# A change to a kernel

A Trainium2 kernel in raw Bass. Each change is traced through the code before it is run; then its result is given, and at the end why.

## The inputs

From the reference program:

~~~python
kernel_name = 'mk_seq_postln_d1_jaxref_r8_59e7ca'
~~~

The reference program's inputs, by name, type and shape:

~~~text
L0_attn_x: float32 [32, 256, 128]
L0_attn_W_in: float32 [512, 128]
L0_attn_conv_w: float32 [256, 1, 4]
L0_attn_conv_b: float32 [256]
L0_attn_W_x: float32 [33, 256]
L0_attn_A_log: float32 [256, 16]
L0_attn_D_param: float32 [256]
L0_attn_W_dt: float32 [256, 1]
L0_attn_b_dt: float32 [256]
L0_attn_W_out: float32 [128, 256]
L0_ffn_w1_w: float32 [512, 128]
L0_ffn_w1_s: float32 [512]
L0_ffn_w2_w: float32 [512, 128]
L0_ffn_w2_s: float32 [512]
L0_ffn_h1_w: float32 [512, 512]
L0_ffn_h1_s: float32 [512]
L0_ffn_h2_w: float32 [512, 512]
L0_ffn_h2_s: float32 [512]
L0_ffn_w3_w: float32 [128, 512]
L0_ffn_w3_s: float32 [128]
~~~

## The kernel

This version passes the check below. Parts that the changes do not touch are left out, as marked.

~~~python
from contextlib import ExitStack
import numpy as np
import concourse.bass as bass
from concourse import mybir
F32 = mybir.dt.float32
ALU = mybir.AluOpType
ACT = mybir.ActivationFunctionType
P = 128
SEQS, SEQ, DM = 32, 256, 128
DI, NS, TAPS = 256, 16, 4
NC = DI // P
HID = 512
NH = HID // P
TB = 512
NT = TB // P
PER = TB // SEQ
NB = SEQS * SEQ // TB
SN, SD = 8, 16
NG = NS // SN
GT = 4
GROUPS = NG * DI // SD // GT
TILES = GROUPS * GT
STEPS = TILES // 2
HALF = STEPS // NC
PARITIES = 2
LOADS = NC * PARITIES
SLOTS = 3
DA_RING = 8
H_PAIRS = 4
P_PAIRS = 4
AHEAD = 6
EPS = 1e-5
CW, CB, DP, WD, BD = 0, 4, 5, 6, 7
CHP = 8
def states_of(k):
    return (0, 0, 1, 1, 1, 1, 0, 0)[k]
def build(nc, xT, xtok, win, wx, chp, alog, cwrow, sel, wout, w1, w2, h1, h2, w3, scales, w3s, ident_in, out):
    with ExitStack() as ctx:
        def sb(name, shape, dt=F32):
            return ctx.enter_context(nc.sbuf_tensor(name, shape, dt))
        def ps(name, shape):
            return ctx.enter_context(nc.psum_tensor(name, shape, F32))
        def sem(name):
            return ctx.enter_context(nc.semaphore(name))
        win_sb = sb("win_sb", [P, 2 * DI])
# ... lines 46 to 54 left out
        sc_sb = sb("sc_sb", [P, 4, NH])
        negA = sb("negA", [P, TILES])
        sel_sb = sb("sel_sb", [P, PARITIES, 2 * SD])
        diagD = sb("diagD", [P, NC, P])
        ident = sb("ident", [P, P])
        mhalf, eps = sb("mhalf", [P, NT]), sb("eps", [P, NT])
        xT_sb = sb("xT_sb", [P, TB])
        xtok_sb = sb("xtok_sb", [P, NT, DM])
        conv = sb("conv", [P, NC, TB])
        xs = sb("xs", [P, 2, NC, TB])
# ... lines 65 to 67 left out
        dts = sb("dts", [P, NC, TB])
        xds = sb("xds", [P, NC, TB])
        brep = sb("brep", [P, NG, TB])
        crep = sb("crep", [P, 2, NG, TB])
        dtr = sb("dtr", [P, SLOTS, GT, TB])
        xdr = sb("xdr", [P, SLOTS, GT, TB])
        dA = sb("dA", [P, DA_RING, TB])
# ... lines 75 to 90 left out
        scr_rows = nc.dram_tensor("scr_rows", [2, 2 * NS, TB], F32, kind="Internal").ap()
        scr_dt = nc.dram_tensor("scr_dt", [2, NC, PARITIES, SD, GT, TB], F32, kind="Internal").ap()
        scr_xd = nc.dram_tensor("scr_xd", [2, NC, PARITIES, SD, GT, TB], F32, kind="Internal").ap()
        U = [ps(f"U{i}", [P, TB]) for i in range(2)]
        X = ps("X", [P, TB])
        Y = [ps(f"Y{c}", [P, TB]) for c in range(NC)]
        G = [ps(f"G{i}", [P, TB]) for i in range(3)]
        s_win, s_chp, s_ident, s_wx, s_weights = (sem("s_win"), sem("s_chp"), sem("s_ident"), sem("s_wx"),
                                                  sem("s_weights"))
        s_alog, s_cw, s_wc1, s_sel, s_diag = sem("s_alog"), sem("s_cw"), sem("s_wc1"), sem("s_sel"), sem("s_diag")
        s_zero, s_aexp, s_aneg, s_w3s = sem("s_zero"), sem("s_aexp"), sem("s_aneg"), sem("s_w3s")
        s_pre0, s_soft0 = sem("s_pre0"), sem("s_soft0")
        s_dt0, s_xd0 = sem("s_dt0"), sem("s_xd0")
        s_xT, s_xtok = sem("s_xT"), sem("s_xtok")
        s_ip, s_conv0, s_tap, s_c1, s_xs = sem("s_ip"), sem("s_conv0"), sem("s_tap"), sem("s_c1"), sem("s_xs")
        s_conv1 = sem("s_conv1")
        s_z, s_zc, s_zs = sem("s_z"), sem("s_zc"), sem("s_zs")
        s_pr, s_rows, s_store = sem("s_pr"), sem("s_rows"), sem("s_store")
        s_b = [sem(f"s_b{g}") for g in range(NG)]
        s_c = [[sem(f"s_c{par}{g}") for g in range(NG)] for par in range(2)]
        s_dtb, s_pre, s_soft, s_dt, s_xd = sem("s_dtb"), sem("s_pre"), sem("s_soft"), sem("s_dt"), sem("s_xd")
        s_dts = [sem(f"s_dts{c}") for c in range(NC)]
        s_xds = [sem(f"s_xds{c}") for c in range(NC)]
        s_dtr = [sem(f"s_dtr{i}") for i in range(SLOTS)]
        s_xdr = [sem(f"s_xdr{i}") for i in range(SLOTS)]
        s_X, s_start = sem("s_X"), sem("s_start")
        s_dA, s_u, s_h, s_p, s_y = sem("s_dA"), sem("s_u"), sem("s_h"), sem("s_p"), sem("s_y")
        s_gate, s_op = sem("s_gate"), sem("s_op")
        s_r1, s_l1, s_rs1, s_x1, s_x1t, s_x1c = (sem("s_r1"), sem("s_l1"), sem("s_rs1"), sem("s_x1"), sem("s_x1t"),
# ... lines 120 to 125 left out
        def halves(x):
            return x.rearrange("p (s t) -> p s t", s=PER)
        def flat(x):
            return x.rearrange("p a b -> p (a b)")
        def tile_of(x, t):
            return x[:, t * P:(t + 1) * P]
        G0, G1, G2, Y0, Y1 = G[0][:], G[1][:], G[2][:], Y[0][:], Y[1][:]
        BROWS0, BDT0 = U[1][:], G2
        BROWS, BDT = G1, G2
        BZ = G2
        BOUT, BX1, BW3 = Y1, Y1, G0
        BGATE = (G2, G1, Y1, G2)
        BUP = (Y1, G2, G1, G0)
        BH1 = (G0, G1, G2, G0)
        BH2 = (G1, G2, G0, G1)
        BLAST = (U[0][:], U[1][:], X[:], Y0)
        def bank_in(b):
            return G0 if b < 2 else Y0
        def bank_c1(b):
            return G1 if b < 2 else Y0
        def rows_of(b, t):
            return scr_rows[b % 2, :, t * P:(t + 1) * P]
        def load_of(k):
            c, i = divmod(k, GROUPS // NC)
            return c, i % PARITIES, i < PARITIES
        def group_no(b, c, e):
            return LOADS * b + PARITIES * c + e
        def slot_of(b, k):
            c, e, _ = load_of(k)
            return group_no(b, c, e) % SLOTS
        def rounds(run):
            for j in range(NB + 2):
                run(j, j < NB, j + 2 < NB, j + 1 < NB, 1 <= j <= NB, j >= 2)
        block = ctx.enter_context(nc.Block())
        @block.sync
        def _(sp):
            def load_xT(b):
                sp.dma_start(xT_sb[:], xT[:, bass.ts(b, TB)]).then_inc(s_xT, 16)
            def store_rows(b, ts):
                for t in ts:
                    sp.dma_start(rows_of(b, t), rows[t * 2 * NS:(t + 1) * 2 * NS, :]).then_inc(s_store, 16)
            def spread_C(b, gs):
                for g in gs:
                    piece = scr_rows[b % 2, NS + g * SN:NS + (g + 1) * SN, :]
                    sp.dma_start(crep[:, b % 2, g, :], piece.unsqueeze(0).to_broadcast([SD, SN, TB])).then_inc(s_c[b % 2][g], 16)
            def spread_B(b, g):
                if b > 0:
                    sp.wait_ge(s_X, 3 * b - g)
                piece = scr_rows[b % 2, g * SN:(g + 1) * SN, :]
                sp.dma_start(brep[:, g, :], piece.unsqueeze(0).to_broadcast([SD, SN, TB])).then_inc(s_b[g], 16)
            def store_steps(b, c, scr, x, s_stored):
                to = scr[b % 2, c].rearrange("e d q t -> q (e d) t")
                for q in range(GT):
                    sp.dma_start(to[q], x[q * 2 * SD:(q + 1) * 2 * SD, c, :]).then_inc(s_stored[c], 16)
            def spread_steps(b, c, e, scr, o, s_o):
                slot = group_no(b, c, e) % SLOTS
                piece = scr[b % 2, c, e].rearrange("d q t -> d (q t)")
                sp.dma_start(flat(o[:, slot, :, :]), piece.unsqueeze(1).to_broadcast([SD, SN, GT * TB])).then_inc(s_o[slot], 16)
            load_xT(0)
            sp.dma_start(wc1[:], cwrow.to_broadcast([P, TAPS * P])).then_inc(s_cw, 16)
            sp.dma_start(wx_sb[:], wx.rearrange("(c p) m -> p c m", p=P)).then_inc(s_wx, 16)
            sp.dma_start(ident[:], ident_in).then_inc(s_ident, 16)
            sp.dma_start(sel_sb[:], sel).then_inc(s_sel, 16)
            sp.dma_start(sc_sb[:], scales).then_inc(s_weights, 16)
            sp.dma_start(wout_sb[:], wout.rearrange("(c p) m -> p c m", p=P)).then_inc(s_weights, 16)
            sp.wait_ge(s_rows, 1)
            store_rows(0, range(0, NT, 2))
            sp.wait_ge(s_store, 16 * NT)
            spread_B(0, 0)
            spread_C(0, (0,))
            sp.wait_ge(s_dt, 1)
            store_steps(0, 0, scr_dt, dts, s_dts)
            sp.wait_ge(s_xd, 1)
            store_steps(0, 0, scr_xd, xds, s_xds)
            sp.wait_ge(s_dts[0], 16 * GT)
            spread_steps(0, 0, 0, scr_dt, dtr, s_dtr)
            sp.wait_ge(s_xds[0], 16 * GT)
            spread_steps(0, 0, 0, scr_xd, xdr, s_xdr)
            spread_steps(0, 0, 1, scr_dt, dtr, s_dtr)
            spread_steps(0, 0, 1, scr_xd, xdr, s_xdr)
            spread_B(0, 1)
            spread_C(0, (1,))
            sp.wait_ge(s_z, 2)
            load_xT(1)
            sp.wait_ge(s_dt, 2)
            store_steps(0, 1, scr_dt, dts, s_dts)
            sp.wait_ge(s_xd, 2)
            store_steps(0, 1, scr_xd, xds, s_xds)
            sp.wait_ge(s_dts[1], 16 * GT)
            spread_steps(0, 1, 0, scr_dt, dtr, s_dtr)
            sp.wait_ge(s_xds[1], 16 * GT)
            spread_steps(0, 1, 0, scr_xd, xdr, s_xdr)
            sp.dma_start(w1_sb[:], w1).then_inc(s_weights, 16)
            sp.dma_start(w2_sb[:], w2).then_inc(s_weights, 16)
            sp.dma_start(h1_sb[:], h1.rearrange("(c p) m -> p c m", p=P)).then_inc(s_weights, 16)
            sp.dma_start(h2_sb[:], h2.rearrange("(c p) m -> p c m", p=P)).then_inc(s_weights, 16)
            sp.dma_start(w3_sb[:], w3.rearrange("(c p) m -> p c m", p=P)).then_inc(s_weights, 16)
            sp.dma_start(w3s_sb, w3s.to_broadcast([P, DM])).then_inc(s_weights, 16)
            def run(j, scan, intake, front, back, tail):
                I, A, F, T = j + 2, j + 1, j - 1, j - 2
                if scan and j > 0:
                    sp.wait_ge(s_u, TILES * j)
                    spread_steps(j, 1, 0, scr_xd, xdr, s_xdr)
                if scan:
                    sp.wait_ge(s_dA, TILES * j + 3 * GT)
                    spread_steps(j, 1, 1, scr_dt, dtr, s_dtr)
                    if back:
                        sp.wait_ge(s_r1, F + 1)
                    sp.dma_start(xtok_sb[:], xtok[bass.ts(j, TB), :].rearrange("(t p) m -> p t m", p=P)).then_inc(s_xtok, 16)
                if intake:
                    sp.wait_ge(s_c1, A + 1)
                    sp.wait_ge(s_z, 2 * A + 2)
                    load_xT(I)
                if scan:
                    sp.wait_ge(s_u, TILES * j + 3 * GT)
                    spread_steps(j, 1, 1, scr_xd, xdr, s_xdr)
                if front:
                    sp.wait_ge(s_rows, A + 1)
                    store_rows(A, range(NT))
                    sp.wait_ge(s_dt, 2 * A + 1)
                    store_steps(A, 0, scr_dt, dts, s_dts)
                    sp.wait_ge(s_xd, 2 * A + 1)
                    store_steps(A, 0, scr_xd, xds, s_xds)
                if front:
                    sp.wait_ge(s_dts[0], 16 * GT * (A + 1))
                    sp.wait_ge(s_dA, TILES * j + 4 * GT)
                    spread_steps(A, 0, 0, scr_dt, dtr, s_dtr)
                    sp.wait_ge(s_dt, 2 * A + 2)
                    store_steps(A, 1, scr_dt, dts, s_dts)
                    sp.wait_ge(s_xds[0], 16 * GT * (A + 1))
                    sp.wait_ge(s_u, TILES * j + 4 * GT)
                    spread_steps(A, 0, 0, scr_xd, xdr, s_xdr)
                    sp.wait_ge(s_xd, 2 * A + 2)
                    store_steps(A, 1, scr_xd, xds, s_xds)
                    sp.wait_ge(s_store, 16 * NT * (A + 1))
                    spread_B(A, 0)
                    spread_C(A, (0,))
                if front:
                    sp.wait_ge(s_dA, TILES * j + 7 * GT)
                    spread_steps(A, 0, 1, scr_dt, dtr, s_dtr)
                    sp.wait_ge(s_u, TILES * j + 7 * GT)
                    spread_steps(A, 0, 1, scr_xd, xdr, s_xdr)
                    spread_B(A, 1)
                    spread_C(A, (1,))
                if tail:
                    sp.wait_ge(s_yo, T + 1)
                    sp.dma_start(out[bass.ts(T, TB), :].rearrange("(t p) m -> p t m", p=P), yo[:]).then_inc(s_out, 16)
                if front:
                    sp.wait_ge(s_dts[1], 16 * GT * (A + 1))
                    sp.wait_ge(s_dA, TILES * A)
                    spread_steps(A, 1, 0, scr_dt, dtr, s_dtr)
                    sp.wait_ge(s_xds[1], 16 * GT * (A + 1))
# ... lines 278 to 280 left out
        def _(pool):
            def add_dt(b, c):
                pool.wait_ge(s_soft, 4 * b - 4 + 2 * c + 2)
                nc.gpsimd.tensor_tensor(dts[:, c, :], dts[:, c, :], soft[:, c, :], ALU.add).then_inc(s_dt, 1)
            def times_dt(b, c):
                pool.wait_ge(s_dt, 2 * b + 1 + c)
                pool.wait_ge(s_xs, 2 * b + 1 + c)
                if b > 0:
                    pool.wait_ge(s_xds[c], 16 * GT * b)
                nc.gpsimd.tensor_tensor(xds[:, c, :], dts[:, c, :], xs[:, b % 2, c, :], ALU.mult).then_inc(s_xd, 1)
            def output_term(b, v):
                g = states_of(v // 2)
                if v in (0, HALF // 2):
                    pool.wait_ge(s_c[b % 2][g], 16 * (b // 2 + 1))
                if v >= P_PAIRS or b > 0:
                    pool.wait_ge(s_y, GROUPS * b + (v - P_PAIRS) // 2 + 1)
                pool.wait_ge(s_h, TILES * b + 2 * v + 2)
                hs, qs = 2 * (v % H_PAIRS), 2 * (v % P_PAIRS)
                nc.gpsimd.tensor_tensor(pb[:, qs:qs + 2, :], hb[:, hs:hs + 2, :],
                                        crep[:, b % 2, g:g + 1, :].to_broadcast([P, 2, TB]), ALU.mult).then_inc(s_p, 1)
            def rsqrt(mv, ve, rs, s_l, s_rs, b):
                pool.wait_ge(s_l, 2 * b + 2)
                nc.gpsimd.tensor_tensor(ve[:], mv[:, :, 1], eps[:], ALU.add).then_inc(s_rs, 1)
                pool.wait_ge(s_rs, 2 * b + 1)
                nc.gpsimd.tensor_tensor(rs[:], ve[:], mhalf[:], ALU.pow).then_inc(s_rs, 1)
            def normalise(o, r, mv, ve, rs, s_l, s_rs, s_cent, s_o, b):
                rsqrt(mv, ve, rs, s_l, s_rs, b)
                nc.gpsimd.tensor_tensor(o[:], r[:], mv[:, :, 0:1].to_broadcast([P, NT, DM]), ALU.subtract).then_inc(s_cent, 1)
                pool.wait_ge(s_rs, 2 * b + 2)
                pool.wait_ge(s_cent, b + 1)
                nc.gpsimd.tensor_tensor(o[:], o[:], rs[:].unsqueeze(2).to_broadcast([P, NT, DM]), ALU.mult).then_inc(s_o, 1)
# ... lines 312 to 321 left out
            def run(j, scan, intake, front, back, tail):
                I, A, F, T = j + 2, j + 1, j - 1, j - 2
                for v in range(STEPS):
                    if v == 4 and back:
                        rF = r1[:, F % 2, :, :]
                        normalise(rF, rF, mv1, ve1, rs1, s_l1, s_rs1, s_cent1, s_x1, F)
                    if v == 13 and tail:
                        if j == NB + 1:
                            rsqrt(mv2, ve2, rs2, s_l2, s_rs2, T)
                            continue
                        normalise(yo, r2, mv2, ve2, rs2, s_l2, s_rs2, s_cent2, s_yo, T)
                    if v in (7, 8) and back:
                        for m in range(2 * (v - 7), 2 * (v - 7) + 2):
                            pool.wait_ge(s_sg, 4 * F + 1 + m)
                            pool.wait_ge(s_upc, 4 * F + 1 + m)
                            nc.gpsimd.tensor_tensor(hid[:, m, :], hid[:, m, :], up[:, m, :], ALU.mult).then_inc(s_hid, 1)
                    if v == 9 and front:
                        add_dt(A, 0)
                        times_dt(A, 0)
                    if v == 11 and front:
                        add_dt(A, 1)
                    if v == 12 and front:
                        times_dt(A, 1)
                    if scan:
                        output_term(j, v)
            rounds(run)
        @block.scalar
        def _(act):
            def decay(b, u):
                k, q = divmod(u, GT)
                c, e, fresh = load_of(k)
                slot = slot_of(b, k)
                if fresh and q == 0:
                    act.wait_ge(s_dtr[slot], 16 * (group_no(b, c, e) // SLOTS + 1))
                if u >= DA_RING or b > 0:
                    act.wait_ge(s_h, TILES * b + u - DA_RING + 1)
                nc.scalar.activation(halves(dA[:, u % DA_RING, :])[:, :, 1:SEQ], halves(dtr[:, slot, q, :])[:, :, 1:SEQ],
                                     ACT.Exp, scale=negA[:, u:u + 1]).then_inc(s_dA, 1)
            def fill_X(b, i):
                g = i % 2
                if i < 2:
                    act.wait_ge(s_b[g], 16 * (b + 1))
                if b > 0 or i > 0:
                    act.wait_ge(s_u, TILES * b + (0, 2 * GT, 6 * GT)[i])
                nc.scalar.activation(X[:], brep[:, g, :], ACT.Copy).then_inc(s_X, 1)
            def conv_first(b):
                act.wait_ge(s_ip, b + 1)
                nc.scalar.activation(conv[:, 0, :], bank_in(b), ACT.Identity, bias=chp_sb[:, 0, CB:CB + 1],
                                     scale=chp_sb[:, 0, CW + TAPS - 1:CW + TAPS]).then_inc(s_conv0, 1)
            def copy_conv(b):
                act.wait_ge(s_c1, b + 1)
                nc.scalar.activation(conv[:, 1, :], bank_c1(b), ACT.Identity, bias=chp_sb[:, 1, CB:CB + 1]).then_inc(s_conv1, 1)
            def silu_conv(b, c):
                if c == 0:
                    act.wait_ge(s_tap, 3 * b + 3)
                else:
                    act.wait_ge(s_conv1, b + 1)
                nc.scalar.activation(xs[:, b % 2, c, :], conv[:, c, :], ACT.Silu).then_inc(s_xs, 1)
            def copy_z(b, c):
                act.wait_ge(s_z, 2 * b + 1 + c)
                nc.scalar.activation(zs[:, b % 2, c, :], BZ, ACT.Copy).then_inc(s_zc, 1)
            def silu_z(b):
                act.wait_ge(s_zc, 2 * b + 2)
                z = flat(zs[:, b % 2, :, :])
                nc.scalar.activation(z, z, ACT.Silu).then_inc(s_zs, 1)
            def copy_rows(b):
                act.wait_ge(s_pr, b + 1)
                if b > 0:
                    act.wait_ge(s_store, 16 * NT * b)
                nc.scalar.activation(rows[:], (BROWS if b else BROWS0)[:, 0:P], ACT.Copy).then_inc(s_rows, 1)
# ... lines 392 to 402 left out
            def softplus_part(c, f):
                o = soft if f == ACT.Abs else dts
                nc.scalar.activation(o[:, c, :], BDT0, f, bias=chp_sb[:, c, BD:BD + 1],
                                     scale=chp_sb[:, c, WD:WD + 1]).then_inc(s_pre0, 1)
            def softplus_rest(c):
                act.wait_ge(s_pre0, 2 * c + 2)
                nc.scalar.activation(soft[:, c, :], soft[:, c, :], ACT.Exp, scale=-1.0).then_inc(s_soft0, 1)
                act.wait_ge(s_soft0, 2 * c + 1)
                nc.scalar.activation(soft[:, c, :], soft[:, c, :], ACT.Ln, bias=1.0).then_inc(s_soft0, 1)
            def gelu(o, kind, banks, s_in, s_done, b, ms):
                for m in ms:
                    act.wait_ge(s_in, 4 * b + 1 + m)
                    nc.scalar.activation(o[:, m, :], banks[m], ACT.Gelu, scale=sc_sb[:, kind, m:m + 1]).then_inc(s_done, 1)
# ... lines 416 to 436 left out
            softplus_rest(1)
            act.wait_ge(s_alog, 16)
            nc.scalar.activation(negA[:], negA[:], ACT.Exp).then_inc(s_aexp, 1)
            act.wait_ge(s_aexp, 1)
            nc.scalar.mul(negA[:], negA[:], -1.0).then_inc(s_aneg, 1)
            copy_z(0, 0)
            copy_z(0, 1)
            fill_X(0, 0)
            act.wait_ge(s_aneg, 1)
            act.wait_ge(s_zero, 3)
            for u in range(AHEAD):
                decay(0, u)
            def run(j, scan, intake, front, back, tail):
                I, A, F, T = j + 2, j + 1, j - 1, j - 2
                if j == 1:
                    act.wait_ge(s_weights, 16 * 8)
                for v in range(STEPS):
# ... lines 454 to 461 left out
                            decay(A, u - TILES)
                    if v == 3 and scan:
                        fill_X(j, 1)
                    if v == 0 and j == 0:
                        conv_first(1)
                    if v == 2 and j == 0:
                        copy_conv(1)
                    if v == 1 and tail:
                        gelu(g2, 3, BH2, s_h2, s_g2, T, (0, 1))
                    if v == 3 and front:
                        copy_z(A, 0)
                    if v == 4 and tail:
                        gelu(g2, 3, BH2, s_h2, s_g2, T, (2, 3))
                    if v == (1 if back else 4) and front:
                        silu_conv(A, 0)
                        silu_conv(A, 1)
                        act.preload_act_table_set("natural_log_exp_and_others")
# ... lines 479 to 512 left out
        def _(dve):
            def taps(b):
                for s in range(1, TAPS):
                    k = TAPS - 1 - s
                    if s == 1:
                        dve.wait_ge(s_conv0, b + 1)
                    else:
                        dve.wait_ge(s_tap, 3 * b + s - 1)
                    acc = halves(conv[:, 0, :])[:, :, s:SEQ]
                    nc.vector.scalar_tensor_tensor(out=acc, in0=halves(bank_in(b))[:, :, 0:SEQ - s],
                                                   scalar=chp_sb[:, 0, CW + k:CW + k + 1], in1=acc,
                                                   op0=ALU.mult, op1=ALU.add).then_inc(s_tap, 1)
            def gate(b, c):
                dve.wait_ge(s_y, GROUPS * b + GROUPS // NC * (c + 1))
                dve.wait_ge(s_zs, b + 1)
                if b > 0:
                    dve.wait_ge(s_op, b)
                nc.vector.tensor_tensor(gT[:, c, :], Y[c][:], zs[:, b % 2, c, :], ALU.mult).then_inc(s_gate, 1)
# ... lines 531 to 550 left out
            dve.wait_ge(s_xs, 2)
            nc.vector.tensor_tensor(xds[:, 0, :], dts[:, 0, :], xs[:, 0, 0, :], ALU.mult).then_inc(s_xd, 1)
            def run(j, scan, intake, front, back, tail):
                I, A, F, T = j + 2, j + 1, j - 1, j - 2
                for v in range(STEPS):
                    if scan:
                        k, q = divmod(2 * v, GT)
                        c, e, fresh = load_of(k)
                        slot = slot_of(j, k)
                        if fresh and q == 0:
                            dve.wait_ge(s_xdr[slot], 16 * (group_no(j, c, e) // SLOTS + 1))
                        if v in (0, 4, 12):
                            dve.wait_ge(s_X, 3 * j + 1 + (0, 4, 12).index(v))
                        for i in range(2):
                            if v > 0 or j > 0:
                                dve.wait_ge(s_h, TILES * j + 2 * v + i - 1)
                            nc.vector.tensor_tensor(U[i][:], X[:], xdr[:, slot, q + i, :], ALU.mult).then_inc(s_u, 1)
                        if v >= H_PAIRS or j > 0:
                            dve.wait_ge(s_p, STEPS * j + v - H_PAIRS + 1)
                        for i in range(2):
                            u = 2 * v + i
                            dve.wait_ge(s_dA, TILES * j + u + 1)
                            dve.wait_ge(s_u, TILES * j + u + 1)
                            nc.vector.tensor_tensor_scan(hb[:, 2 * (v % H_PAIRS) + i, :], dA[:, u % DA_RING, :], U[i][:],
                                                         0.0, ALU.mult, ALU.add).then_inc(s_h, 1)
                    if v == 1 and j == 0:
                        taps(1)
                    if v == 1 and back:
                        gate(F, 1)
                    if v == 1 and j == 1:
                        dve.wait_ge(s_weights, 16 * 8)
                        nc.vector.tensor_tensor(w3_sb[:], w3_sb[:], w3s_sb.unsqueeze(1).to_broadcast([P, NH, DM]),
                                                ALU.mult).then_inc(s_w3s, 1)
# ... lines 584 to 619 left out
        @block.tensor
        def _(pe):
            def in_proj(b):
                nc.tensor.matmul(bank_in(b), win_sb[:, 0:P], xT_sb[:], start=True, stop=True).then_inc(s_ip, 1)
            def in_conv(b):
                for s in range(TAPS):
                    last = nc.tensor.matmul(halves(bank_c1(b))[:, :, s:SEQ], wc1[:, TAPS - 1 - s, :],
                                            halves(xT_sb[:])[:, :, 0:SEQ - s], start=(s == 0), stop=(s == TAPS - 1),
                                            skip_group_check=True)
                last.then_inc(s_c1, 1)
            def z_proj(b, c):
                nc.tensor.matmul(BZ, win_sb[:, DI + c * P:DI + (c + 1) * P], xT_sb[:], start=True, stop=True).then_inc(s_z, 1)
            def rows_proj(b):
                for c in (0, 1) if b else (1, 0):
                    pe.wait_ge(s_xs, (2 * b + 1 + c) if b else 2 - c)
                    for t in range(NT):
                        quarter = slice(t * 2 * NS, (t + 1) * 2 * NS)
                        last = nc.tensor.matmul((BROWS if b else BROWS0)[quarter, 0:P], wx_sb[:, c, 0:2 * NS],
                                                tile_of(xs[:, b % 2, c, :], t), start=(c == (0 if b else 1)),
                                                stop=(c == (1 if b else 0)), skip_group_check=True,
                                                tile_position=(0, t * 2 * NS))
                last.then_inc(s_pr, 1)
            def dt_proj(b):
                for c in range(NC):
                    last = nc.tensor.matmul(BDT if b else BDT0, wx_sb[:, c, 2 * NS:2 * NS + 1].to_broadcast([P, P]),
                                            xs[:, b % 2, c, :], start=(c == 0), stop=(c == NC - 1))
                last.then_inc(s_dtb, 1)
            def start_sum(b, c):
                if b > 0:
                    pe.wait_ge(s_gate, 2 * b - 1 + c)
                pe.wait_ge(s_xs, 2 * b + 1 + c)
                nc.tensor.matmul(Y[c][:], diagD[:, c, :], xs[:, b % 2, c, :], start=True, stop=False,
                                 skip_group_check=True).then_inc(s_start, 1)
            def sum_group(b, k):
                c, e, _ = load_of(k)
                pe.wait_ge(s_p, STEPS * b + 2 * k + 2)
                for q in range(GT):
                    rows32 = slice(q * 2 * SD, (q + 1) * 2 * SD)
                    last = nc.tensor.matmul(Y[c][rows32, :], sel_sb[:, e, :], pb[:, (GT * k + q) % (2 * P_PAIRS), :],
                                            start=False, stop=(k % (GROUPS // NC) == GROUPS // NC - 1),
                                            skip_group_check=True, tile_position=(0, q * 2 * SD))
                last.then_inc(s_y, 1)
            def hidden(to, w, m, x, s_x, s_done, b):
                for k in range(NH):
                    if m == 0:
                        pe.wait_ge(s_x, 4 * b + 1 + k)
                    last = nc.tensor.matmul(to, w[:, k, m * P:(m + 1) * P], x[:, k, :], start=(k == 0), stop=(k == NH - 1))
                last.then_inc(s_done, 1)
            def gate_proj(b, m):
                nc.tensor.matmul(BGATE[m], w1_sb[:, m * P:(m + 1) * P], x1T[:], start=True, stop=True).then_inc(s_ga, 1)
            def up_proj(b, m):
                nc.tensor.matmul(BUP[m], w2_sb[:, m * P:(m + 1) * P], x1T[:], start=True, stop=True).then_inc(s_up, 1)
            def down_last(b):
                pe.wait_ge(s_g2, 4 * b + 4)
                for t in range(NT):
                    for k in range(NH):
                        last = nc.tensor.matmul(BLAST[t][:, 0:P], tile_of(g2[:, k, :], t), w3_sb[:, k, :],
                                                start=(k == 0), stop=(k == NH - 1), skip_group_check=True)
                    last.then_inc(s_w3t, 1)
            def down(b):
                pe.wait_ge(s_w3s, 1)
                pe.wait_ge(s_g2, 4 * b + 4)
                for k in range(NH):
                    for t in range(NT):
                        last = nc.tensor.matmul(tile_of(BW3, t), tile_of(g2[:, k, :], t), w3_sb[:, k, :],
                                                start=(k == 0 and t == 0), stop=(k == NH - 1), skip_group_check=True)
                last.then_inc(s_w3, 1)
            def out_proj(b):
                pe.wait_ge(s_gate, 2 * b + 2)
                for t in range(NT):
                    for c in range(NC):
                        last = nc.tensor.matmul(tile_of(BOUT, t), tile_of(gT[:, c, :], t), wout_sb[:, c, :],
                                                start=(t == 0 and c == 0), stop=(c == NC - 1), skip_group_check=True)
                last.then_inc(s_op, 1)
            def turn_x1(b):
                pe.wait_ge(s_x1, b + 1)
                for t in range(NT):
                    last = nc.tensor.transpose(tile_of(BX1, t), x1[:, b % 2, t, :], ident[:])
                last.then_inc(s_x1t, 1)
            pe.wait_ge(s_win, 16)
            pe.wait_ge(s_xT, 16)
            in_proj(0)
            pe.wait_ge(s_wc1, 1)
            in_conv(0)
            pe.wait_ge(s_wx, 16)
            rows_proj(0)
            dt_proj(0)
            pe.wait_ge(s_pre0, 4)
            z_proj(0, 0)
            pe.wait_ge(s_zc, 1)
            z_proj(0, 1)
            pe.wait_ge(s_ident, 16)
            pe.wait_ge(s_diag, NC)
            pe.wait_ge(s_sel, 16)
            def run(j, scan, intake, front, back, tail):
                I, A, F, T = j + 2, j + 1, j - 1, j - 2
                if j == 1:
                    pe.wait_ge(s_weights, 16 * 8)
                for v in range(STEPS):
                    if v == 1 and back:
                        sum_group(F, GROUPS - 1)
                    if v >= 3 and v % 2 and scan:
                        sum_group(j, (v - 3) // 2)
                    if v == 0 and j == 0:
                        pe.wait_ge(s_xT, 16 * 2)
                        pe.wait_ge(s_tap, 3)
                        in_proj(1)
                    if v == 1 and j == 0:
                        in_conv(1)
                    if v == 0 and tail and j != NB:
                        hidden(BH2[1], h2_sb, 1, g1, s_g1, s_h2, T)
                    if v == 1 and tail and j != NB:
                        hidden(BH2[2], h2_sb, 2, g1, s_g1, s_h2, T)
                    if v == 2 and scan:
                        if j > 0 and front:
                            pe.wait_ge(s_conv1, A + 1)
                        start_sum(j, 0)
                    if v == 2 and front:
                        if tail:
                            pe.wait_ge(s_g2, 4 * T + 2)
                        elif back:
# ... lines 741 to 746 left out
                    if v == 3 and tail:
                        pe.wait_ge(s_g2, 4 * T + 1)
                        hidden(BH2[3], h2_sb, 3, g1, s_g1, s_h2, T)
                    if v == 4 and front:
                        pe.wait_ge(s_zc, 2 * A + 1)
                        z_proj(A, 1)
                    if v == 4 and tail:
# ... lines 754 to 802 left out
                            pe.wait_ge(s_rows, A + 1)
                        hidden(BH1[1], h1_sb, 1, hid, s_hid, s_h1, F)
                    if v == 10 and intake:
                        pe.wait_ge(s_xT, 16 * I + 16)
                        pe.wait_ge(s_gate, 2 * j + 1)
                        in_proj(I)
                    if v == 13 and intake:
                        pe.wait_ge(s_tap, 3 * I + 3)
                        in_conv(I)
                    if v == 11 and back:
# ... lines 813 to 825 left out
def kernel(L0_attn_x, L0_attn_W_in, L0_attn_conv_w, L0_attn_conv_b, L0_attn_W_x, L0_attn_A_log, L0_attn_D_param,
# ... lines 827 to 830 left out
    def arr(a):
        return np.asarray(a)
    def chan(a, k):
        return arr(a).reshape(NC, P, k).transpose(1, 0, 2)
    x = arr(L0_attn_x).reshape(SEQS * SEQ, DM)
    chp = np.concatenate([chan(L0_attn_conv_w, TAPS), chan(L0_attn_conv_b, 1), chan(L0_attn_D_param, 1),
                          chan(L0_attn_W_dt, 1), chan(L0_attn_b_dt, 1)], axis=2)
    by_tile = arr(L0_attn_A_log).reshape(NC, GT, PARITIES, SD, NG, SN)
    alog = np.stack([by_tile[k // (GROUPS // NC), q, k % PARITIES, :, states_of(k), :].reshape(P)
                     for k in range(GROUPS) for q in range(GT)], axis=1)
    sel = np.zeros((SD, SN, PARITIES, PARITIES, SD), dtype=np.float32)
    for d in range(SD):
        for e in range(PARITIES):
            sel[d, :, e, e, d] = 1.0
    cwrow = arr(L0_attn_conv_w).reshape(DI, TAPS)[P:].T.reshape(1, TAPS * P)
    scales = np.stack([arr(s).reshape(NH, P).T for s in (L0_ffn_w1_s, L0_ffn_w2_s, L0_ffn_h1_s, L0_ffn_h2_s)], axis=1)
    ins = {
        "xT": x.T, "xtok": x, "win": arr(L0_attn_W_in).T, "wx": arr(L0_attn_W_x).T, "chp": chp, "alog": alog,
        "cwrow": cwrow, "sel": sel.reshape(P, PARITIES, 2 * SD),
        "wout": arr(L0_attn_W_out).T, "w1": arr(L0_ffn_w1_w).T, "w2": arr(L0_ffn_w2_w).T,
        "h1": arr(L0_ffn_h1_w).T, "h2": arr(L0_ffn_h2_w).T, "w3": arr(L0_ffn_w3_w).T, "scales": scales,
        "w3s": arr(L0_ffn_w3_s).reshape(1, DM), "ident_in": np.eye(P, dtype=np.float32),
# ... lines 853 to 855 left out
    for name, a in ins.items():
        arrays[f"{name}_d"] = np.ascontiguousarray(a)
        args[name] = nc.dram_tensor(f"{name}_d", list(a.shape), mybir.dt.from_np(arrays[f"{name}_d"].dtype),
                                    kind="ExternalInput").ap()
    args["out"] = nc.dram_tensor("out_d", [SEQS * SEQ, DM], F32, kind="ExternalOutput").ap()
# ... lines 861 to 864 left out
~~~

## The check

Each version is built for the chip and then run in the instruction-level simulator with its race detector on. The run must end, and the outputs must be finite and agree with the reference within bounds. A version can fail by a data race, a semaphore race, a deadlock, NaN or inf, wrong values, a read of memory that it has not written, or a refusal by the build. The simulator fills memory that was never written with NaN and refuses most reads of bytes that still belong to an earlier tile. The race detector takes semaphore waits and drains, with what follows from them, as order. Queue order serves between TensorE's matmuls and transposes, except in the row-tile case below; on another engine it does not order a compute instruction's write after an earlier compute instruction's read, whatever the distance. It also counts as data races, when nothing orders them, two engines on one PSUM bank and 32-partition quadrant, reads included; two matmuls from different row tiles of one tiling mode into one bank and quadrant; and two Pool instructions in which different Q7 cores both read or both write the same 16 partitions, the cores being counted from each operand's start partition. A wait on an engine's compute instruction covers its earlier compute instructions. Most reads of SBUF or PSUM bytes last written under another tensor's name are refused, padding included.

## Change 1, to the kernel above

~~~diff
--- before.py
+++ after.py
@@ -34,7 +34,7 @@
 CHP = 8
 def states_of(k):
     return (0, 0, 1, 1, 1, 1, 0, 0)[k]
-def build(nc, xT, xtok, win, wx, chp, alog, cwrow, sel, wout, w1, w2, h1, h2, w3, scales, w3s, ident_in, out):
+def build(nc, xT, xtok, win, wx, chp, alog, cwrow, sel, rep, wout, w1, w2, h1, h2, w3, scales, w3s, ident_in, out):
     with ExitStack() as ctx:
         def sb(name, shape, dt=F32):
             return ctx.enter_context(nc.sbuf_tensor(name, shape, dt))
@@ -55,10 +55,11 @@
         sc_sb = sb("sc_sb", [P, 4, NH])
         negA = sb("negA", [P, TILES])
         sel_sb = sb("sel_sb", [P, PARITIES, 2 * SD])
+        rep_sb = sb("rep_sb", [P, PARITIES, P])
         diagD = sb("diagD", [P, NC, P])
         ident = sb("ident", [P, P])
         mhalf, eps = sb("mhalf", [P, NT]), sb("eps", [P, NT])
-        xT_sb = sb("xT_sb", [P, TB])
+        xT_sb = sb("xT_sb", [P, 2, TB])
         xtok_sb = sb("xtok_sb", [P, NT, DM])
         conv = sb("conv", [P, NC, TB])
         xs = sb("xs", [P, 2, NC, TB])
@@ -97,11 +98,11 @@
         G = [ps(f"G{i}", [P, TB]) for i in range(3)]
         s_win, s_chp, s_ident, s_wx, s_weights = (sem("s_win"), sem("s_chp"), sem("s_ident"), sem("s_wx"),
                                                   sem("s_weights"))
-        s_alog, s_cw, s_wc1, s_sel, s_diag = sem("s_alog"), sem("s_cw"), sem("s_wc1"), sem("s_sel"), sem("s_diag")
+        s_alog, s_cw, s_wc1, s_sel, s_diag, s_rep = sem("s_alog"), sem("s_cw"), sem("s_wc1"), sem("s_sel"), sem("s_diag"), sem("s_rep")
         s_zero, s_aexp, s_aneg, s_w3s = sem("s_zero"), sem("s_aexp"), sem("s_aneg"), sem("s_w3s")
         s_pre0, s_soft0 = sem("s_pre0"), sem("s_soft0")
         s_dt0, s_xd0 = sem("s_dt0"), sem("s_xd0")
-        s_xT, s_xtok = sem("s_xT"), sem("s_xtok")
+        s_xT, s_xtok = [sem(f"s_xT{i}") for i in range(2)], sem("s_xtok")
         s_ip, s_conv0, s_tap, s_c1, s_xs = sem("s_ip"), sem("s_conv0"), sem("s_tap"), sem("s_c1"), sem("s_xs")
         s_conv1 = sem("s_conv1")
         s_z, s_zc, s_zs = sem("s_z"), sem("s_zc"), sem("s_zs")
@@ -113,6 +114,7 @@
         s_xds = [sem(f"s_xds{c}") for c in range(NC)]
         s_dtr = [sem(f"s_dtr{i}") for i in range(SLOTS)]
         s_xdr = [sem(f"s_xdr{i}") for i in range(SLOTS)]
+        s_rdt, s_rxd = sem("s_rdt"), sem("s_rxd")
         s_X, s_start = sem("s_X"), sem("s_start")
         s_dA, s_u, s_h, s_p, s_y = sem("s_dA"), sem("s_u"), sem("s_h"), sem("s_p"), sem("s_y")
         s_gate, s_op = sem("s_gate"), sem("s_op")
@@ -130,7 +132,8 @@
         def tile_of(x, t):
             return x[:, t * P:(t + 1) * P]
         G0, G1, G2, Y0, Y1 = G[0][:], G[1][:], G[2][:], Y[0][:], Y[1][:]
-        BROWS0, BDT0 = U[1][:], G2
+        BROWS0, BDT0 = U[1][:], U[0][:]
+        BREP = (G0, G1, G2, Y1)
         BROWS, BDT = G1, G2
         BZ = G2
         BOUT, BX1, BW3 = Y1, Y1, G0
@@ -145,13 +148,17 @@
             return G1 if b < 2 else Y0
         def rows_of(b, t):
             return scr_rows[b % 2, :, t * P:(t + 1) * P]
-        def load_of(k):
+        def by_product(b, k):
+            return b == 0 and k < 3
+        def load_of(b, k):
             c, i = divmod(k, GROUPS // NC)
-            return c, i % PARITIES, i < PARITIES
+            return c, i % PARITIES, k == 3 if b == 0 and c == 0 else i < PARITIES
+        def loads_up_to(n):
+            return n // SLOTS + (0 if n % SLOTS == 0 else 1)
         def group_no(b, c, e):
             return LOADS * b + PARITIES * c + e
         def slot_of(b, k):
-            c, e, _ = load_of(k)
+            c, e, _ = load_of(b, k)
             return group_no(b, c, e) % SLOTS
         def rounds(run):
             for j in range(NB + 2):
@@ -160,7 +167,7 @@
         @block.sync
         def _(sp):
             def load_xT(b):
-                sp.dma_start(xT_sb[:], xT[:, bass.ts(b, TB)]).then_inc(s_xT, 16)
+                sp.dma_start(xT_sb[:, b % 2, :], xT[:, bass.ts(b, TB)]).then_inc(s_xT[b % 2], 16)
             def store_rows(b, ts):
                 for t in ts:
                     sp.dma_start(rows_of(b, t), rows[t * 2 * NS:(t + 1) * 2 * NS, :]).then_inc(s_store, 16)
@@ -182,12 +189,14 @@
                 piece = scr[b % 2, c, e].rearrange("d q t -> d (q t)")
                 sp.dma_start(flat(o[:, slot, :, :]), piece.unsqueeze(1).to_broadcast([SD, SN, GT * TB])).then_inc(s_o[slot], 16)
             load_xT(0)
+            sp.dma_start(rep_sb[:], rep).then_inc(s_rep, 16)
             sp.dma_start(wc1[:], cwrow.to_broadcast([P, TAPS * P])).then_inc(s_cw, 16)
             sp.dma_start(wx_sb[:], wx.rearrange("(c p) m -> p c m", p=P)).then_inc(s_wx, 16)
             sp.dma_start(ident[:], ident_in).then_inc(s_ident, 16)
             sp.dma_start(sel_sb[:], sel).then_inc(s_sel, 16)
             sp.dma_start(sc_sb[:], scales).then_inc(s_weights, 16)
             sp.dma_start(wout_sb[:], wout.rearrange("(c p) m -> p c m", p=P)).then_inc(s_weights, 16)
+            load_xT(1)
             sp.wait_ge(s_rows, 1)
             store_rows(0, range(0, NT, 2))
             sp.wait_ge(s_store, 16 * NT)
@@ -197,24 +206,22 @@
             store_steps(0, 0, scr_dt, dts, s_dts)
             sp.wait_ge(s_xd, 1)
             store_steps(0, 0, scr_xd, xds, s_xds)
+            spread_B(0, 1)
             sp.wait_ge(s_dts[0], 16 * GT)
-            spread_steps(0, 0, 0, scr_dt, dtr, s_dtr)
+            spread_steps(0, 0, 1, scr_dt, dtr, s_dtr)
             sp.wait_ge(s_xds[0], 16 * GT)
-            spread_steps(0, 0, 0, scr_xd, xdr, s_xdr)
-            spread_steps(0, 0, 1, scr_dt, dtr, s_dtr)
             spread_steps(0, 0, 1, scr_xd, xdr, s_xdr)
-            spread_B(0, 1)
-            spread_C(0, (1,))
-            sp.wait_ge(s_z, 2)
-            load_xT(1)
             sp.wait_ge(s_dt, 2)
             store_steps(0, 1, scr_dt, dts, s_dts)
             sp.wait_ge(s_xd, 2)
             store_steps(0, 1, scr_xd, xds, s_xds)
+            spread_C(0, (1,))
             sp.wait_ge(s_dts[1], 16 * GT)
             spread_steps(0, 1, 0, scr_dt, dtr, s_dtr)
             sp.wait_ge(s_xds[1], 16 * GT)
             spread_steps(0, 1, 0, scr_xd, xdr, s_xdr)
+            spread_steps(0, 1, 1, scr_dt, dtr, s_dtr)
+            spread_steps(0, 1, 1, scr_xd, xdr, s_xdr)
             sp.dma_start(w1_sb[:], w1).then_inc(s_weights, 16)
             sp.dma_start(w2_sb[:], w2).then_inc(s_weights, 16)
             sp.dma_start(h1_sb[:], h1.rearrange("(c p) m -> p c m", p=P)).then_inc(s_weights, 16)
@@ -227,8 +234,9 @@
                     sp.wait_ge(s_u, TILES * j)
                     spread_steps(j, 1, 0, scr_xd, xdr, s_xdr)
                 if scan:
-                    sp.wait_ge(s_dA, TILES * j + 3 * GT)
-                    spread_steps(j, 1, 1, scr_dt, dtr, s_dtr)
+                    if j > 0:
+                        sp.wait_ge(s_dA, TILES * j + 3 * GT)
+                        spread_steps(j, 1, 1, scr_dt, dtr, s_dtr)
                     if back:
                         sp.wait_ge(s_r1, F + 1)
                     sp.dma_start(xtok_sb[:], xtok[bass.ts(j, TB), :].rearrange("(t p) m -> p t m", p=P)).then_inc(s_xtok, 16)
@@ -236,7 +244,7 @@
                     sp.wait_ge(s_c1, A + 1)
                     sp.wait_ge(s_z, 2 * A + 2)
                     load_xT(I)
-                if scan:
+                if scan and j > 0:
                     sp.wait_ge(s_u, TILES * j + 3 * GT)
                     spread_steps(j, 1, 1, scr_xd, xdr, s_xdr)
                 if front:
@@ -349,13 +357,15 @@
         def _(act):
             def decay(b, u):
                 k, q = divmod(u, GT)
-                c, e, fresh = load_of(k)
+                c, e, fresh = load_of(b, k)
                 slot = slot_of(b, k)
-                if fresh and q == 0:
-                    act.wait_ge(s_dtr[slot], 16 * (group_no(b, c, e) // SLOTS + 1))
+                if by_product(b, k):
+                    act.wait_ge(s_rdt, u + 1)
+                elif fresh and q == 0:
+                    act.wait_ge(s_dtr[slot], 16 * loads_up_to(group_no(b, c, e)))
                 if u >= DA_RING or b > 0:
                     act.wait_ge(s_h, TILES * b + u - DA_RING + 1)
-                nc.scalar.activation(halves(dA[:, u % DA_RING, :])[:, :, 1:SEQ], halves(dtr[:, slot, q, :])[:, :, 1:SEQ],
+                nc.scalar.activation(halves(dA[:, u % DA_RING, :])[:, :, 1:SEQ], halves(BREP[q] if by_product(b, k) else dtr[:, slot, q, :])[:, :, 1:SEQ],
                                      ACT.Exp, scale=negA[:, u:u + 1]).then_inc(s_dA, 1)
             def fill_X(b, i):
                 g = i % 2
@@ -439,12 +449,12 @@
             nc.scalar.activation(negA[:], negA[:], ACT.Exp).then_inc(s_aexp, 1)
             act.wait_ge(s_aexp, 1)
             nc.scalar.mul(negA[:], negA[:], -1.0).then_inc(s_aneg, 1)
-            copy_z(0, 0)
-            copy_z(0, 1)
-            fill_X(0, 0)
             act.wait_ge(s_aneg, 1)
             act.wait_ge(s_zero, 3)
-            for u in range(AHEAD):
+            for u in range(2):
+                decay(0, u)
+            fill_X(0, 0)
+            for u in range(2, AHEAD):
                 decay(0, u)
             def run(j, scan, intake, front, back, tail):
                 I, A, F, T = j + 2, j + 1, j - 1, j - 2
@@ -462,17 +472,19 @@
                             decay(A, u - TILES)
                     if v == 3 and scan:
                         fill_X(j, 1)
-                    if v == 0 and j == 0:
+                    if v == 2 and j == 0:
                         conv_first(1)
-                    if v == 2 and j == 0:
                         copy_conv(1)
+                        copy_z(0, 0)
+                    if v == 3 and j == 0:
+                        copy_z(0, 1)
                     if v == 1 and tail:
                         gelu(g2, 3, BH2, s_h2, s_g2, T, (0, 1))
-                    if v == 3 and front:
+                    if v == (3 if back else 4) and front:
                         copy_z(A, 0)
                     if v == 4 and tail:
                         gelu(g2, 3, BH2, s_h2, s_g2, T, (2, 3))
-                    if v == (1 if back else 4) and front:
+                    if v == (1 if back else 5) and front:
                         silu_conv(A, 0)
                         silu_conv(A, 1)
                         act.preload_act_table_set("natural_log_exp_and_others")
@@ -555,16 +567,22 @@
                 for v in range(STEPS):
                     if scan:
                         k, q = divmod(2 * v, GT)
-                        c, e, fresh = load_of(k)
+                        c, e, fresh = load_of(j, k)
                         slot = slot_of(j, k)
                         if fresh and q == 0:
-                            dve.wait_ge(s_xdr[slot], 16 * (group_no(j, c, e) // SLOTS + 1))
-                        if v in (0, 4, 12):
+                            dve.wait_ge(s_xdr[slot], 16 * loads_up_to(group_no(j, c, e)))
+                        if by_product(j, k):
+                            dve.wait_ge(s_b[states_of(k)], 16)
+                        elif v in (0, 4, 12):
                             dve.wait_ge(s_X, 3 * j + 1 + (0, 4, 12).index(v))
                         for i in range(2):
                             if v > 0 or j > 0:
                                 dve.wait_ge(s_h, TILES * j + 2 * v + i - 1)
-                            nc.vector.tensor_tensor(U[i][:], X[:], xdr[:, slot, q + i, :], ALU.mult).then_inc(s_u, 1)
+                            if by_product(j, k):
+                                dve.wait_ge(s_rxd, 2 * v + i + 1)
+                                nc.vector.tensor_tensor(U[i][:], BREP[q + i], brep[:, states_of(k), :], ALU.mult).then_inc(s_u, 1)
+                            else:
+                                nc.vector.tensor_tensor(U[i][:], X[:], xdr[:, slot, q + i, :], ALU.mult).then_inc(s_u, 1)
                         if v >= H_PAIRS or j > 0:
                             dve.wait_ge(s_p, STEPS * j + v - H_PAIRS + 1)
                         for i in range(2):
@@ -573,7 +591,7 @@
                             dve.wait_ge(s_u, TILES * j + u + 1)
                             nc.vector.tensor_tensor_scan(hb[:, 2 * (v % H_PAIRS) + i, :], dA[:, u % DA_RING, :], U[i][:],
                                                          0.0, ALU.mult, ALU.add).then_inc(s_h, 1)
-                    if v == 1 and j == 0:
+                    if v == 4 and j == 0:
                         taps(1)
                     if v == 1 and back:
                         gate(F, 1)
@@ -620,15 +638,16 @@
         @block.tensor
         def _(pe):
             def in_proj(b):
-                nc.tensor.matmul(bank_in(b), win_sb[:, 0:P], xT_sb[:], start=True, stop=True).then_inc(s_ip, 1)
+                pe.wait_ge(s_xT[b % 2], 16 * (b // 2 + 1))
+                nc.tensor.matmul(bank_in(b), win_sb[:, 0:P], xT_sb[:, b % 2, :], start=True, stop=True).then_inc(s_ip, 1)
             def in_conv(b):
                 for s in range(TAPS):
                     last = nc.tensor.matmul(halves(bank_c1(b))[:, :, s:SEQ], wc1[:, TAPS - 1 - s, :],
-                                            halves(xT_sb[:])[:, :, 0:SEQ - s], start=(s == 0), stop=(s == TAPS - 1),
+                                            halves(xT_sb[:, b % 2, :])[:, :, 0:SEQ - s], start=(s == 0), stop=(s == TAPS - 1),
                                             skip_group_check=True)
                 last.then_inc(s_c1, 1)
             def z_proj(b, c):
-                nc.tensor.matmul(BZ, win_sb[:, DI + c * P:DI + (c + 1) * P], xT_sb[:], start=True, stop=True).then_inc(s_z, 1)
+                nc.tensor.matmul(BZ, win_sb[:, DI + c * P:DI + (c + 1) * P], xT_sb[:, b % 2, :], start=True, stop=True).then_inc(s_z, 1)
             def rows_proj(b):
                 for c in (0, 1) if b else (1, 0):
                     pe.wait_ge(s_xs, (2 * b + 1 + c) if b else 2 - c)
@@ -651,7 +670,7 @@
                 nc.tensor.matmul(Y[c][:], diagD[:, c, :], xs[:, b % 2, c, :], start=True, stop=False,
                                  skip_group_check=True).then_inc(s_start, 1)
             def sum_group(b, k):
-                c, e, _ = load_of(k)
+                c, e, _ = load_of(b, k)
                 pe.wait_ge(s_p, STEPS * b + 2 * k + 2)
                 for q in range(GT):
                     rows32 = slice(q * 2 * SD, (q + 1) * 2 * SD)
@@ -696,18 +715,29 @@
                 for t in range(NT):
                     last = nc.tensor.transpose(tile_of(BX1, t), x1[:, b % 2, t, :], ident[:])
                 last.then_inc(s_x1t, 1)
+            def replicate(e, q, x, s_o):
+                rows32 = slice(q * 2 * SD, (q + 1) * 2 * SD)
+                nc.tensor.matmul(BREP[q], rep_sb[rows32, e, :], x[rows32, 0, :], start=True, stop=True,
+                                 skip_group_check=True, tile_position=(q * 2 * SD, 0)).then_inc(s_o, 1)
             pe.wait_ge(s_win, 16)
-            pe.wait_ge(s_xT, 16)
             in_proj(0)
             pe.wait_ge(s_wc1, 1)
             in_conv(0)
             pe.wait_ge(s_wx, 16)
             rows_proj(0)
             dt_proj(0)
-            pe.wait_ge(s_pre0, 4)
-            z_proj(0, 0)
-            pe.wait_ge(s_zc, 1)
-            z_proj(0, 1)
+            pe.wait_ge(s_rep, 16)
+            pe.wait_ge(s_dt, 1)
+            for q in range(GT):
+                replicate(0, q, dts, s_rdt)
+            pe.wait_ge(s_xd, 1)
+            for k in range(3):
+                for q in range(GT):
+                    pe.wait_ge(s_dA, GT * k + q + 1)
+                    replicate(k % PARITIES, q, xds, s_rxd)
+                for q in range(GT) if k < 2 else ():
+                    pe.wait_ge(s_u, GT * k + q + 1)
+                    replicate(1 - k % PARITIES, q, dts, s_rdt)
             pe.wait_ge(s_ident, 16)
             pe.wait_ge(s_diag, NC)
             pe.wait_ge(s_sel, 16)
@@ -720,12 +750,16 @@
                         sum_group(F, GROUPS - 1)
                     if v >= 3 and v % 2 and scan:
                         sum_group(j, (v - 3) // 2)
-                    if v == 0 and j == 0:
-                        pe.wait_ge(s_xT, 16 * 2)
-                        pe.wait_ge(s_tap, 3)
+                    if v == 1 and j == 0:
+                        pe.wait_ge(s_u, 3 * GT - 3)
                         in_proj(1)
-                    if v == 1 and j == 0:
+                        pe.wait_ge(s_u, 3 * GT - 2)
                         in_conv(1)
+                        pe.wait_ge(s_u, 3 * GT - 1)
+                        z_proj(0, 0)
+                    if v == 3 and j == 0:
+                        pe.wait_ge(s_zc, 1)
+                        z_proj(0, 1)
                     if v == 0 and tail and j != NB:
                         hidden(BH2[1], h2_sb, 1, g1, s_g1, s_h2, T)
                     if v == 1 and tail and j != NB:
@@ -734,7 +768,7 @@
                         if j > 0 and front:
                             pe.wait_ge(s_conv1, A + 1)
                         start_sum(j, 0)
-                    if v == 2 and front:
+                    if v == (2 if back else 4) and front:
                         if tail:
                             pe.wait_ge(s_g2, 4 * T + 2)
                         elif back:
@@ -747,7 +781,7 @@
                     if v == 3 and tail:
                         pe.wait_ge(s_g2, 4 * T + 1)
                         hidden(BH2[3], h2_sb, 3, g1, s_g1, s_h2, T)
-                    if v == 4 and front:
+                    if v == (4 if back else 5) and front:
                         pe.wait_ge(s_zc, 2 * A + 1)
                         z_proj(A, 1)
                     if v == 4 and tail:
@@ -803,7 +837,6 @@
                             pe.wait_ge(s_rows, A + 1)
                         hidden(BH1[1], h1_sb, 1, hid, s_hid, s_h1, F)
                     if v == 10 and intake:
-                        pe.wait_ge(s_xT, 16 * I + 16)
                         pe.wait_ge(s_gate, 2 * j + 1)
                         in_proj(I)
                     if v == 13 and intake:
@@ -842,11 +875,12 @@
     for d in range(SD):
         for e in range(PARITIES):
             sel[d, :, e, e, d] = 1.0
+    rep = np.tile(sel.reshape(P, PARITIES, 2 * SD).transpose(2, 1, 0), (GT, 1, 1))
     cwrow = arr(L0_attn_conv_w).reshape(DI, TAPS)[P:].T.reshape(1, TAPS * P)
     scales = np.stack([arr(s).reshape(NH, P).T for s in (L0_ffn_w1_s, L0_ffn_w2_s, L0_ffn_h1_s, L0_ffn_h2_s)], axis=1)
     ins = {
         "xT": x.T, "xtok": x, "win": arr(L0_attn_W_in).T, "wx": arr(L0_attn_W_x).T, "chp": chp, "alog": alog,
-        "cwrow": cwrow, "sel": sel.reshape(P, PARITIES, 2 * SD),
+        "cwrow": cwrow, "sel": sel.reshape(P, PARITIES, 2 * SD), "rep": rep,
         "wout": arr(L0_attn_W_out).T, "w1": arr(L0_ffn_w1_w).T, "w2": arr(L0_ffn_w2_w).T,
         "h1": arr(L0_ffn_h1_w).T, "h2": arr(L0_ffn_h2_w).T, "w3": arr(L0_ffn_w3_w).T, "scales": scales,
         "w3s": arr(L0_ffn_w3_s).reshape(1, DM), "ident_in": np.eye(P, dtype=np.float32),
~~~

### Trace

1. Hunks in order.
 - `rep` argument and `rep_sb` [P,2,P]; `xT_sb` becomes two slots; `s_xT` a list of two; new `s_rep`, `s_rdt`, `s_rxd`.
 - `BDT0` moves from G2 to U[0]; `BREP = (G0, G1, G2, Y1)`.
 - `by_product`, `load_of(b, k)`, `loads_up_to`: batch 0, k<3 takes steps from PSUM instead of `dtr`/`xdr`.
 - Sync queue: `load_xT(1)` earlier, load (0,0,0) gone, (0,1,1) moved into the preamble, `spread_B(0,1)` earlier.
 - ScalarE: `decay` reads BREP; `fill_X(0,0)` after two decays; `conv_first(1)`, `copy_conv(1)`, `copy_z(0,·)` move to v=2,3 of round 0.
 - VectorE: batch 0 k<3 multiplies `BREP[q + i]` by `brep`; its `s_X` wait becomes an `elif`; `taps(1)` moves to v=4.
 - TensorE: `replicate`, new preamble loops, `in_proj(1)`, `in_conv(1)`, `z_proj(0,·)` inside round 0.
 - Host: `rep` built from `sel`.

2. Constants: NG=2, GROUPS=8, GT=4, TILES=32, STEPS=16, four groups per c. Batch 0, k=0,1,2 have e=0,1,0 and states 0,0,1. They cover u=0..11, v=0..5. k=3 (u=12..15, v=6,7) has e=1, state 1, and reads slot 1.

3. `rep` values: `sel` as [P,2,32] transposed is [(e d),e,p], tiled four times to 128 rows. Row 32q+16e+d feeds partitions of d, which agrees with `store_steps`' "q (e d) t". Operands start at partitions 0, 32, 64, 96, legal row tiles. Each BREP bank sees only row tile q, so no two row tiles share a bank. `rep_sb` is filled by its DMA, with `pe.wait_ge(s_rep, 16)` before use. Closed.

4. Do the first replicates overwrite live G0 or G1? `pe.wait_ge(s_dt, 1)` depends on softplus of `dt_proj(0)`, which followed both `s_xs` increments. The second of those follows `s_tap` 3, and the first is the increment of the ScalarE read of `bank_c1(0)` itself, so the readers of `bank_in(0)` and `bank_c1(0)` are done. U[0] and U[1] are read by ScalarE in the preamble. VectorE writes them after `s_rxd` 1 and 2, which follow `s_dA` 1 and 2 from later ScalarE instructions. Closed; the softplus emission is partly left out.

5. The replicate loop. Initial dts: `s_rdt` 1..4, e=0. k=0: each xds replicate waits `s_dA` q+1, then `s_rxd` 1..4; next dts (e=1) waits `s_u` q+1, then `s_rdt` 5..8. k=1: `s_dA` 5..8, `s_rxd` 5..8, then dts e=0 after `s_u` 5..8, `s_rdt` 9..12. k=2: `s_rxd` 9..12. `decay` waits `s_rdt` u+1 and VectorE waits `s_rxd` u+1, so both counts match. Each bank alternates writer and waited reader.

6. Batch 1 into those banks: `in_proj(1)` to G0 waits `s_u` 9 (u=8, q=0), `in_conv(1)` to G1 waits 10, `z_proj(0,0)` to G2 waits 11. The last readers are u=8, 9, 10. Closed by those three waits.

7. Deadlock? VectorE at v=4 issues u=8,9 before `taps(1)`, which needs `s_conv0` 2, hence `in_proj(1)` after `s_u` 9: available. `z_proj(0,0)` needs u=10 at v=5; VectorE gets there after `taps(1)`, and `conv_first(1)` precedes `copy_z(0,0)` on ScalarE. VectorE's v=4 and v=5 need `s_p` 1 and 2, which Pool gives without `s_y`. No cycle in the printed lines.

8. Slot counts: `loads_up_to(1)`=1, (2)=1, (3)=1, (4)=2, (6)=2. Slot 0 loses group 0, so group 3 is its first load: 16. Consistent. Preamble loading of (0,1,1) into slot 0 overwrites nothing, since group 0 never uses it.

9. xT slots: `load_xT(1)` goes to slot 1, `load_xT(2)` to slot 0 after `s_c1` 2 and `s_z` 4; `z_proj(0,·)` on slot 0 is covered. `in_proj` waits 16*(b//2+1) on the slot's own semaphore. Closed.

10. X in batch 0. `fill_X(0, 0)` copies state 0 but nobody uses it as k=0,1 read `brep`. `fill_X(j, 1)` at ScalarE v=3 copies state 1. The first VectorE read of X is now v=6, u=12: `tensor_tensor(U[i][:], X[:], xdr[:, slot, q + i, :], ...)`. Which wait orders it after that fill? The `s_X` wait sits in `elif v in (0, 4, 12)`. At v=0 and v=4 `by_product(0, k)` is true (k=0, k=2), so the first branch runs and only `s_b` is waited. At v=6, k=3, `by_product` is false, but 6 is not in (0, 4, 12). No `s_X` wait precedes the read; the first is at v=12 for 3.

11. Could another wait cover it? Before the v=6 multiply, VectorE has waited:
 - `s_dA` up to 12 (u=11). With AHEAD=6 and two decays per step, ScalarE gives u=10,11 at v=2 and u=12,13 at v=3; the loop itself is partly left out, but the printed `decay(A, u - TILES)` stands ahead of `fill_X(j, 1)`. Decay 11 precedes the fill.
 - `s_conv0` 2 from `conv_first(1)`, issued at ScalarE v=2, also before the fill.
 - `s_rxd` 12, from TensorE that itself waited only `s_dA` 12.
 - `s_p` 2 at v=5, from Pool v=1, which rests on early scans and `s_c`.
 - `s_xdr[1]` 16, a load that does not depend on X; `s_h` 11, its own.
 None follows the fill. The `s_dA` 13 wait stands after the multiplies, and decay 12 itself precedes the fill.

12. Is the fill safely early in time? ScalarE reaches it after `copy_z(0, 0)`, which needs `z_proj(0, 0)` after `s_u` 11, that is, VectorE's v=5. Then come decays 12 and 13. VectorE meanwhile has one multiply and two scans left before v=6. The two are close and unordered, so X may even hold state 0 or be half written. X is one PSUM bank written by ScalarE and read by VectorE: both a data conflict and a bank conflict, which the Trainium skill says any two engines on one bank and quadrant raise.

13. Remaining: `fill_X(0,1)` against `fill_X(0,0)`: `s_u` 8 follows `s_rxd` 8, `s_dA` 8, later than fill 0. `spread_B(1,1)` over `brep` follows `s_u` 28, past the u=11 read. Y1 for `start_sum(0,1)` lies in left-out lines.

14. Forecast: the build should go through and the preamble should be ordered, but VectorE's batch 0 v=6 read of X has no order after ScalarE's `fill_X(0, 1)`. A data race is expected first; wrong values are only its possible consequence.

Verdict before the run: it fails with a data race (chance of passing: 4 in 100).

### Result

The version failed with a data race.

~~~text
PsumBankConflict: PSUM bank conflict (core 0): DVE READ(X) and the earlier Activation WRITE(X) both use PSUM bank 2, partitions 0-31, and nothing orders them: the earlier instruction is Activation instruction #38 and engine DVE is only synchronized with Activation instructions through #33.
Prior Instruction I-2507 : ACT Activation wait:S[s_u]>=8 out=[dt.float32@X_set:[[512, 128], [1, 512]]] in=[dt.float32@brep_set+512:[[1024, 128], [1, 512]], 0, 1, 0] func=ActivationFunctionType.Copy  update:S[s_X]++1
Current Instruction I-4892 : DVE TensorTensor wait:S[s_h]>=11 out=[dt.float32@U0_set:[[512, 128], [1, 512]]] in=[dt.float32@X_set:[[512, 128], [1, 512]], dt.float32@xdr_set+2048:[[6144, 128], [1, 512]]] op=AluOpType.mult  update:S[s_u]++1
~~~

## Trying a fix

Step 10 found it: the DVE multiply waiting `s_h` 11 is batch 0's v=6, reading X; Activation #38, waiting `s_u` 8, is `fill_X(0, 1)`. DVE is synchronized only through #33. A repair can supply `s_X` 2 there, the first use of X.

~~~diff
--- before.py
+++ after.py
@@ -576,4 +576,6 @@
                         elif v in (0, 4, 12):
                             dve.wait_ge(s_X, 3 * j + 1 + (0, 4, 12).index(v))
+                        elif j == 0 and v == 6:
+                            dve.wait_ge(s_X, 2)
                         for i in range(2):
                             if v > 0 or j > 0:
~~~

`fill_X(0, 0)` and `fill_X(0, 1)` raise `s_X` to 2, so the wait covers the write of X. It closes no cycle in the printed lines: ScalarE needs `s_u` 8 for the fill and, through `z_proj(0, 0)`, `s_u` 11 before it, both given by v=5. The v=12 wait still counts 3. The remaining risk is a second fault in left-out lines, such as `start_sum(0, 1)` on Y1 or `z_proj(1, 0)` on G2. That risk is moderate. Chance of passing: 72 in 100.

The patched version passed the check.

The run confirms that the `s_X` 2 wait orders the read and that round 0 still ends; the patched version was not run on a chip. The patch cures the fault and gives up only the unordered overlap. Restoring the wait at v=4 would not do: `fill_X(0, 1)` follows `copy_z(0, 0)`, which needs `s_u` 11 from v=5. The forecast's second-fault risk rested on left-out lines; none showed.

## Why change 1 failed

In the earlier kernel batch 0 first needed this fill at v=4, and the `s_X` wait for 2 stood there. The wait must stand before the first trip that reads the new fill.

Rule, from the message and the Trainium skill's PSUM page: two engines on one bank and quadrant need a semaphore order. A chip would be exposed: overlap raises `PSUM_COLLISION`, and an early read takes wrong X.

The trace in hindsight. The forecast was right. Step 10 decided it, by running the `elif` with real v and k; step 11 ruled out the other waits. Both hold. Step 1 errs in listing `copy_conv(1)` among the calls that move, since it stood at v=2 of round 0 before the change. Step 6 puts `z_proj(0, 0)` under batch 1, though it belongs to batch 0; its count of 11 is right. Step 11's decay positions rested on left-out ScalarE lines, as it said; steps 4 and 13 also rested on left-out lines, for the softplus emission and Y1. The pass of the patched version settles the build and, for the simulator, the replicate order, slot counts, xT slots and deadlock doubts of steps 3 to 9. Step 12's suggestion that X might still hold state 0 or be half written was not shown by a run.

To carry over. When a change gives some loop trips another data source ahead of an `elif` that holds a wait at fixed trip numbers, find the first trip that still reads the old buffer and check that a wait for its latest fill stands there.
